# A change to a kernel

A Trainium2 kernel in raw Bass. Each change is traced through the code before it is run; then its result is given, and at the end why.

## The inputs

The reference program's inputs, by name, type and shape:

~~~text
x: float32 [16, 112, 256]
ctx_1024: float32 [16, 375, 256]
mask_Bx1xS2_ik1: int32 [16, 1, 375]
L0_xattn_Wq: float32 [256, 256]
L0_xattn_bq: float32 [256]
L0_xattn_Wk: float32 [256, 256]
L0_xattn_bk: float32 [256]
L0_xattn_Wv: float32 [256, 256]
L0_xattn_bv: float32 [256]
L0_xattn_Wo: float32 [256, 256]
L0_xattn_bo: float32 [256]
L0_xattn_g0: float32 [256]
L0_xattn_beta0: float32 [256]
L0_ffn_gate_w: float32 [256, 8]
L0_ffn_gate_b: float32 [8]
L0_ffn_rw1: float32 [8, 256, 512]
L0_ffn_rb1: float32 [8, 512]
L0_ffn_rw2: float32 [8, 256, 512]
L0_ffn_rb2: float32 [8, 512]
L0_ffn_rw3: float32 [8, 512, 256]
L0_ffn_rb3: float32 [8, 256]
L0_ffn_sw1: float32 [2, 256, 512]
L0_ffn_sb1: float32 [2, 512]
L0_ffn_sw2: float32 [2, 256, 512]
L0_ffn_sb2: float32 [2, 512]
L0_ffn_sw3: float32 [2, 512, 256]
L0_ffn_sb3: float32 [2, 256]
L1_xattn_Wq: float32 [256, 256]
L1_xattn_Wk: float32 [256, 256]
L1_xattn_Wv: float32 [256, 256]
L1_xattn_Wo: float32 [256, 256]
L1_ffn_W: float32 [256, 256]
L1_ffn_b: float32 [256]
L1_ffn_V_r: float32 [256, 32]
L1_ffn_C: float32 [256, 32]
~~~

## The kernel

This version passes the check below. Parts that the changes do not touch are left out, as marked.

~~~python
from contextlib import ExitStack
import concourse.bass as bass
from concourse import mybir
F32 = mybir.dt.float32
BF16 = mybir.dt.bfloat16
I32 = mybir.dt.int32
ALU = mybir.AluOpType
AX_X = mybir.AxisListType.X
ACT = mybir.ActivationFunctionType
P = 128
B, S, D = 16, 112, 256
K = 375
KC = 125
NKC = K // KC
KP = (NKC - 1) * KC + P
C = D // P
G = 4
NG = B // G
GS = G * S
E, SE, H = 8, 2, 512
HM = H // P
NH, HD = 16, 16
NT_E = B * S // P
REGION = B * S + P
ROWS = E * REGION + E * P
# ... lines 26 to 31 stand in the diff
TWO_MINUS_ONES = -1.0 - 0xBF80 / 2.0 ** 23
class Count:
    def __init__(self, turn=0, per=0, base=0):
        self.turn, self.per, self.base, self.n = turn, per, base, 0
    def __call__(self, n=1):
        self.n += n
        return self.now()
    def now(self):
        return self.turn * self.per + (self.base + self.n)
def wait_alone(eng, always, semaphore, value):
    value = eng.to_reg(value)
    eng.wait_ge(always, 1)
    eng.wait_ge(semaphore, value)
def first_layer(nc, ctx, stages, then, dram, x_res, xh_moe, weight1, weight2, slots, expert_row, row_base, weights, mhalf, ps, bank, ident, ones, tiles_ready, scattered, new_semaphore, pool_semaphore, block):
    def sb(name, shape, dt=F32):
        return ctx.enter_context(nc.sbuf_tensor(name, shape, dt))
# ... lines 48 to 50 left out
    (ctxT, ctxn, mask_i, drop, keep, sc, scm, probs, pT, uT, qT, xhT, xh), (wk1, wv1, cT, ka, kr, va), (sw1, sw2, sw3, gluT) = stages
    add = drop
    GE = G * E
    given = gluT[:].rearrange("p m t -> p (m t)")
# ... lines 55 to 57 left out
    cols = sb("cols", [P, 3, C])
    bqk = sb("bqk", [P, C])
# ... lines 60 to 66 stand in the diff
    gw = sb("gw", [P, C, E])
    gb = sb("gb", [S, E])
    sb12 = sb("sb12", [P, 2, SE * HM])
    sb3_b = sb("sb3_b", [S, SE, D])
# ... lines 71 to 79 left out
    rsum = sb("rsum", [S, G])
    rrec = sb("rrec", [S, G])
# ... lines 82 to 87 stand in the diff
    steps = sb("steps", [S, NT_E])
    tiles = sb("tiles", [S, NTILE])
# ... lines 90 to 100 left out
    both = sb("both", [S, G, E])
# ... lines 102 to 104 left out
    places = sb("places", [S, 2, B], I32)
    counts = sb("counts", [S, NG, E])
# ... lines 107 to 113 stand in the diff
    started = sb("started", [S, NTILE, SEG])
    begun = sb("begun", [S, NTILE])
# ... lines 116 to 122 left out
    behind, within = (started[:].rearrange("p t e -> p (t e)")[:, k * B * NTILE:(k + 1) * B * NTILE].rearrange("p (b t) -> p b t", b=B) for k in range(2))
# ... lines 124 to 127 left out
    s = {n: sem(n) for n in (
        "qk_in", "bias_in", "vo_in", "ident_in", "x_in0", "x_in1", "x_in2", "x_in3", "small_in", "wk1_in", "wv1_in", "shared_in", "route_in",
        "ctx_in0", "ctx_in1", "ctx_in2", "ctx_in3", "cT_in0", "cT_in1", "cT_in2", "k_out0", "k_out1", "v_out0", "v_out1",
# ... lines 131 to 137 stand in the diff
    NORMS = {("x", 0): 0, ("x", 1): 1, ("a", 0): 2, ("h", 0): 3, ("x", 2): 4, ("a", 1): 5, ("h", 1): 6, ("x", 3): 7,
             ("a", 2): 8, ("h", 2): 9, ("a", 3): 10, ("h", 3): 11}
    TURNS = {("x", 0): 0, ("x", 1): 1, ("h", 0): 2, ("x", 2): 3, ("h", 1): 4, ("x", 3): 5, ("h", 2): 6, ("h", 3): 7}
    U = SE * HM
    def up_in(i, m):
        if i == NG - 1:
            return (0, 1) if m % 2 else (4, 5)
# ... lines 145 to 150 stand in the diff
    experts, second = then(s)
    @block.sync
    def _(sp):
        def load_inputs(i):
            sp.dma_start(x_res[:, i * G:(i + 1) * G, :], dram["x"][i * G:(i + 1) * G].rearrange("b s d -> s b d")).then_inc(s[f"x_in{i}"], 16)
# ... lines 156 to 190 left out
        for dst, name in ((g0_b, "g0"), (beta_b, "beta0")):
            sp.dma_start(dst[:], dram[name].rearrange("(o n) -> o n", o=1).to_broadcast([S, D])).then_inc(s["small_in"], 16)
# ... lines 193 to 206 left out
        for dst, name in ((before, "before"), (iota, "iota"), (lower, "lower"), (steps, "steps"), (tiles, "tiles"), (region, "region"), (partition, "partition")):
# ... lines 208 to 243 left out
    def _(pool):
# ... lines 245 to 260 left out
        def power(what, i):
            pool.wait_ge(s["mv_ready"], NORMS[what, i] + 1)
            of, to = (mv_x, rstd_x) if what == "x" else (mv, rstd)
# ... lines 264 to 266 left out
        def add_bias(i):
            pool.wait_ge(s["sb3_ready"], 2)
            pool.wait_ge(s["xh1_ready"], (i + 1) * G)
            pool.tensor_tensor(x_res[:, i * G:(i + 1) * G, :], x_res[:, i * G:(i + 1) * G, :],
                               sb3_b[:, 0, :].unsqueeze(1).to_broadcast([S, G, D]), ALU.add).then_inc(s["sb3_added"], 1)
        pool.memset(ones[:], 1.0).then_inc(s["ones_ready"], 1)
        pool.memset(mhalf[:], -0.5).then_inc(s["pool"], 1)
        pool.wait_ge(s["x_in0"], 16)
# ... lines 275 to 287 left out
        pool.tensor_scalar(sb3_b[:, 0, :], sb3_b[:, 0, :], 1.0 / SE, None, ALU.mult).then_inc(s["sb3_ready"], 1)
# ... lines 289 to 294 left out
        for i in range(NG):
# ... lines 296 to 309 left out
            power("a", i)
            if i + 1 == NG:
# ... lines 312 to 318 stand in the diff
        for j in range(G):
            pool.wait_ge(s["p12_ps"], (NG - 1) * U + j + 1)
# ... lines 321 to 323 left out
        for e in range(E):
            if e % 2 == 0:
                pool.wait_ge(s["p12_ps"], (NG - 1) * U + G + e // 2 + 1)
            pool.indirect_dma_start(out=dram["xg"], out_offset=bass.IndirectOffsetOnAxis(ap=pads[:, e:e + 1], axis=0),
# ... lines 328 to 331 left out
    def _(v):
        V, done = nc.vector, s["dve"]
        n = Count()
        stat_at = [0] * G
        def mean_var(what, i, src):
            to = mv_x if what == "x" else mv
# ... lines 338 to 340 left out
            for j in range(G):
                v.wait_ge(done, n.now() - (G - 1 - j))
                if j < G - 1:
                    V.bn_aggr(to[:, j, :], stat[:, j, :])
                else:
                    V.bn_aggr(to[:, j, :], stat[:, j, :]).then_inc(s["mv_ready"], 1)
        def normalized(what, i, dst, sign):
# ... lines 348 to 350 left out
            for j in range(G):
                V.tensor_scalar(dst(j), x_res[:, i * G + j, :], of[:, j, 0:1], by[:, j:j + 1],
                                ALU.subtract, ALU.mult).then_inc(sign, 1)
# ... lines 354 to 365 left out
        def scores(b):
# ... lines 367 to 378 left out
            V.tensor_scalar(nmx[:, j:j + 1], mx[:, j:j + 1], -1.0, None, ALU.mult).then_inc(s["max_ready"], 1)
# ... lines 380 to 384 left out
        def o_out(b):
# ... lines 386 to 390 left out
            V.scalar_tensor_tensor(o_sb[:, j, :], bank[7][0:S, D:2 * D], rrec[:, j:j + 1], bo_b[:],
                                   ALU.mult, ALU.add).then_inc(s["o_read"], 1)
# ... lines 393 to 403 left out
        def centred(i):
            v.wait_ge(s["mv_ready"], NORMS["a", i] + 1)
            for j in range(G):
                V.scalar_tensor_tensor(o_sb[:, j, :], o_sb[:, j, :], mv[:, j, 0:1], g0_b[:], ALU.subtract, ALU.mult).then_inc(done, 1)
                n()
        def scaled(i, at):
            v.wait_ge(s["rstd_ready"], NORMS["a", i] + 1)
            v.wait_ge(s["beta_added"], i + 1)
            for j in range(G):
                v.wait_ge(done, at - (G - 1 - j))
                V.scalar_tensor_tensor(x_res[:, i * G + j, :], o_sb[:, j, :], rstd[:, j:j + 1], x_res[:, i * G + j, :],
                                       ALU.mult, ALU.add).then_inc(done, 1)
                n()
        def hidden_stats(i):
            v.wait_ge(done, n.now())
# ... lines 419 to 435 stand in the diff
            v.wait_ge(s["k1_ready"], b + 1)
            V.tensor_tensor(kr[:], ps[:, 2:4, 0:KP], ka[:, b % 2, 0, :, :], ALU.subtract).then_inc(s["k_read"], 1)
# ... lines 438 to 442 left out
        def keys(b):
            keys_read(b)
            keys_parted(b)
# ... lines 446 to 449 left out
        def gates_below_top(i):
            v.wait_ge(s["l_ps"], i + 1)
            V.tensor_tensor(logits[:], bank[7][0:S, 0:GE].rearrange("p (g e) -> p g e", g=G), over_tokens(gb[:]), ALU.add).then_inc(s["l_read"], 1)
            v.wait_ge(s["l_read"], i + 1)
            V.tensor_reduce(top[:], logits[:], axis=AX_X, op=ALU.max).then_inc(done, 1)
            v.wait_ge(done, n())
            V.tensor_tensor(gates[:], logits[:], wide(top[:]), ALU.subtract).then_inc(s["sub_ready"], 1)
        def gates_weighted(i):
            v.wait_ge(s["exp_ready"], i + 1)
            V.tensor_reduce(top[:], gates[:], axis=AX_X, op=ALU.add).then_inc(done, 1)
# ... lines 460 to 462 left out
            V.tensor_tensor(gates[:], gates[:], wide(top[:]), ALU.mult).then_inc(done, 1)
            n()
        def chosen(i, weight, one):
            weight, one = weight[:, i * G:(i + 1) * G], one[:, i * G:(i + 1) * G, :]
            v.wait_ge(done, n.now())
            V.tensor_reduce(weight, gates[:], axis=AX_X, op=ALU.max).then_inc(done, 1)
# ... lines 469 to 471 left out
            V.tensor_scalar(hit[:], hit[:], -float(E), float(E), ALU.mult, ALU.add).then_inc(done, 1)
# ... lines 473 to 475 left out
            V.tensor_reduce(index[:], cand[:], axis=AX_X, op=ALU.min).then_inc(done, 1)
# ... lines 477 to 479 left out
        def first_out(i):
            v.wait_ge(done, n.now())
            V.scalar_tensor_tensor(gates[:].rearrange("p b e -> p (b e)"), one1[:, i * G:(i + 1) * G, :].rearrange("p b e -> p (b e)"), -2.0,
                                   gates[:].rearrange("p b e -> p (b e)"), ALU.mult, ALU.add).then_inc(done, 1)
            n()
        def both_chosen(i):
            v.wait_ge(done, n.now())
            V.tensor_tensor(both[:], one1[:, i * G:(i + 1) * G, :], one2[:, i * G:(i + 1) * G, :], ALU.add).then_inc(s["both_ready"], 1)
        def slotted(i):
# ... lines 489 to 500 left out
            for k, one in enumerate((one1, one2)):
                V.tensor_tensor(cand[:], one[:, group, :], slot[:], ALU.mult).then_inc(done, 1)
                v.wait_ge(done, n())
                V.tensor_reduce(slot_f[:, k, group], cand[:], axis=AX_X, op=ALU.add).then_inc(done, 1)
# ... lines 505 to 512 left out
        def tiles_counted():
            V.memset(upto[:, 0, :], 0.0).then_inc(done, 1)
            v.wait_ge(done, n())
            V.tensor_tensor(over[:], counts[:].rearrange("p g e -> p (g e)").unsqueeze(2).to_broadcast([S, SEG, NT_E]),
                            steps[:].unsqueeze(1).to_broadcast([S, SEG, NT_E]), ALU.is_gt).then_inc(done, 1)
            v.wait_ge(done, n())
            V.tensor_reduce(upto[:, 1:, :].rearrange("p g e -> p (g e)"), over[:], axis=AX_X, op=ALU.add).then_inc(done, 1)
            v.wait_ge(done, n())
            V.tensor_tensor(ntile[:], upto[:, 1:, :], upto[:, 0:NG, :], ALU.subtract).then_inc(done, 1)
# ... lines 522 to 531 stand in the diff
            V.tensor_copy(first[:, SEG:], before_g[:, NG:]).then_inc(done, 1)
            n()
            n()
        def segments_begun():
            v.wait_ge(done, n.now())
            V.tensor_tensor(started[:], tiles[:].unsqueeze(2).to_broadcast([S, NTILE, SEG]),
                            first[:, 1:].unsqueeze(1).to_broadcast([S, NTILE, SEG]), ALU.is_ge).then_inc(done, 1)
            v.wait_ge(done, n())
            V.tensor_reduce(begun[:], started[:], axis=AX_X, op=ALU.add).then_inc(done, 1)
            n()
        def experts_of_tiles():
            V.tensor_reduce(wraps[:], started[:, :, E - 1::E], axis=AX_X, op=ALU.add).then_inc(done, 1)
            n()
            V.scalar_tensor_tensor(row_of[:], upto[:, 0:NG, :], float(P), region[0:S, :].unsqueeze(1).to_broadcast([S, NG, E]),
                                   ALU.mult, ALU.add).then_inc(done, 1)
            v.wait_ge(done, n())
            V.scalar_tensor_tensor(expert_f[:], wraps[:], -float(E), begun[:], ALU.mult, ALU.add).then_inc(done, 1)
            V.scalar_tensor_tensor(at_first[:, 0:SEG], first[:, 0:SEG], -float(P), row_of[:].rearrange("p g e -> p (g e)"),
                                   ALU.mult, ALU.add).then_inc(done, 1)
            V.tensor_scalar(at_first[:, SEG:], first[:, SEG:], -float(P), float(E * REGION), ALU.mult, ALU.add).then_inc(done, 1)
# ... lines 552 to 556 left out
        def rows_of_tiles():
            v.wait_ge(done, n.now())
            V.tensor_tensor(started[:], started[:], jump[:].unsqueeze(1).to_broadcast([S, NTILE, SEG]), ALU.mult).then_inc(done, 1)
            v.wait_ge(done, n())
            V.tensor_reduce(base_f[:], started[:], axis=AX_X, op=ALU.add).then_inc(done, 1)
            n()
        def moves_of_tiles():
            v.wait_ge(done, n.now())
            V.scalar_tensor_tensor(base_f[:], tiles[:], float(P), base_f[:], ALU.mult, ALU.add).then_inc(done, 1)
            v.wait_ge(done, n())
            V.tensor_copy(row_base[:], base_f[0:1, :]).then_inc(tiles_ready, 1)
            V.scalar_tensor_tensor(shift[:], tiles[:], float(P), base_f[:], ALU.mult, ALU.subtract).then_inc(done, 1)
            n()
        def tiles_behind(k):
            v.wait_ge(done, n.now())
# ... lines 572 to 608 left out
        v.wait_ge(s["fold_ps"], 4)
# ... lines 610 to 641 left out
        for i in range(1, NG):
# ... lines 643 to 646 left out
            scores(b + 2)
            scores(b + 3)
# ... lines 649 to 657 stand in the diff
                keys_parted(b)
            elif i == NG - 1:
                keys_parted(b - 1)
            glu(i - 1, 1)
# ... lines 662 to 684 left out
            at = n.now()
            glu(i - 1, 6)
            scaled(i, at)
# ... lines 688 to 690 left out
            glu(i - 1, 7)
            if i > 1:
                keys_parted(b)
# ... lines 694 to 705 stand in the diff
                    keys_parted(b + 3)
        i = NG - 1
        shared_out(i - 1, 0)
        keys(13)
        shared_out(i - 1, 1)
# ... lines 711 to 714 left out
        chosen(i, weight2, one2)
        both_chosen(i)
# ... lines 717 to 726 stand in the diff
        experts_of_tiles()
        glu(i, 2)
        rows_of_tiles()
        glu(i, 3)
        moves_of_tiles()
        tiles_behind(0)
        glu(i, 4)
        slots_of_outputs(0)
        glu(i, 5)
        tiles_behind(1)
        glu(i, 6)
# ... lines 738 to 752 stand in the diff
                a.wait_ge(s["T_ps"], TURNS[what, i] * C + (c + 1))
                A(dst[:, c, :], bank[6 + c][:, 0:GS], ACT.Copy).then_inc(s["T_ready"], 1)
        def queries(i):
            for m in range(C):
                a.wait_ge(s["q_ps"], i * C + (m + 1))
                A(qT[:, m, :], bank[4 + m][:, 0:GS], ACT.Identity, bias=bqk[:, m:m + 1]).then_inc(s["q_ready"], 1)
        def exps(b):
            j = b % G
            a.wait_ge(s["max_ready"], b + 1)
            A(probs[:, b % 2, :], scm[:, b % 2, :], ACT.Exp, bias=nmx[:, j:j + 1], accum_out=rsum[:, j:j + 1]).then_inc(s["p_ready"], 1)
        def p_out(b):
# ... lines 764 to 766 left out
            A(pT[:, b % 2, :], bank[6][0:KC, 0:NKC * S], ACT.Copy).then_inc(s["pT_ready"], 1)
        def silus(i, m):
            if i == 0 and m == 0:
                a.wait_ge(s["small_in"], 16 * 6)
            a.wait_ge(s["p12_ps"], i * U + (m + 1))
            if i or m >= 2:
                a.wait_ge(s["glu_ready"], i * U + (m - 1))
            A(silu[:, m % 2, :], bank[up_in(i, m)[0]][:, 0:GS], ACT.Silu, bias=sb12[:, 0, m:m + 1]).then_inc(s["silu_ready"], 1)
        def keys(b):
            a.wait_ge(s["k_ps"], b + 1)
            if b >= 2:
                a.wait_ge(s[f"k_out{b % 2}"], b // 2 * 16)
            A(ka[:, b % 2, 0, :, :], ps[:, 2:4, 0:KP], ACT.Copy).then_inc(s["k1_ready"], 1)
        def values(b):
            a.wait_ge(s["v_ps"], b + 1)
            if b >= 2:
                a.wait_ge(s[f"v_out{b % 2}"], b // 2 * 16)
# ... lines 784 to 789 stand in the diff
        exps(0)
        exps(1)
# ... lines 792 to 795 left out
        keys(0)
# ... lines 797 to 808 left out
        def gates_up(i):
            a.wait_ge(s["sub_ready"], i + 1)
            A(gates[:], gates[:], ACT.Exp).then_inc(s["exp_ready"], 1)
        for i in range(1, NG):
# ... lines 813 to 829 left out
            for m in range(4, U - 1):
                silus(i - 1, m)
            if i > 1:
                keys(b)
            else:
                values(b)
            silus(i - 1, U - 1)
            if i > 1 and b < NV:
# ... lines 838 to 849 stand in the diff
                    values(b + 3)
                else:
# ... lines 852 to 865 stand in the diff
        mm = nc.tensor.matmul
        def turn_over(what, i, src):
# ... lines 868 to 900 left out
        def gated(i):
# ... lines 902 to 906 left out
            last.then_inc(s["l_ps"], 1)
# ... lines 908 to 922 left out
        def o(b):
            t.wait_ge(s["uT_ready"], b + 1)
            for c in range(C):
                last = mm(bank[7][0:S, D:2 * D], uT[:, b % 2, c * S:(c + 1) * S], wvo[:, c, :], start=c == 0, stop=c == C - 1)
            last.then_inc(s["o_ps"], 1)
        def up(i, m, halves=range(2)):
            if m == 0 and 0 in halves:
                t.wait_ge(s["shared_in"], 48)
# ... lines 931 to 937 stand in the diff
                if i < NG - 1:
# ... lines 939 to 945 stand in the diff
            for k in halves:
                for c in range(C):
                    last = mm(bank[up_in(i, m)[k]][:, 0:GS], (sw1, sw2)[k][:, e, c, h * P:(h + 1) * P], x1T[:, c, :], start=c == 0, stop=c == C - 1)
            if 1 in halves:
                last.then_inc(s["p12_ps"], 1)
        def down(i, j, blocks=range(U)):
            b = i * G + j
            if 0 in blocks:
# ... lines 954 to 965 stand in the diff
            return ctxT[:, b, :, :] if b < G else cT[:, (b - G) % 3, :, :]
        def keys(b, halves=range(C)):
            if 0 in halves:
                if b < G:
                    t.wait_ge(s[f"ctx_in{b}"], 48)
                else:
                    t.wait_ge(s[f"cT_in{(b - G) % 3}"], ((b - G) // 3 + 1) * 16)
                t.wait_ge(s["k_read"], b)
                if b > G:
                    t.wait_ge(s["v_ready"], min(b, NV))
            for m in halves:
                for c in range(C):
                    last = mm(ps[:, 2 + m, 0:KP], wk1[:, c, m * P:(m + 1) * P], context_T(b)[:, c, :], start=c == 0, stop=c == C - 1)
            if C - 1 in halves:
                last.then_inc(s["k_ps"], 1)
        def values(b, chunks=range(NKC)):
            if 0 in chunks:
                if b < G:
                    t.wait_ge(s["v_ready"], b)
                else:
                    t.wait_ge(s["k_read"], b + 1)
            for k in chunks:
                for c in range(C):
                    last = mm(bank[values_in(b)[k // 2]][0:KC, (k % 2) * D:(k % 2 + 1) * D], context_T(b)[:, c, k * KC:(k + 1) * KC],
                              wv1[:, c, :], start=c == 0, stop=c == C - 1)
            if NKC - 1 in chunks:
                last.then_inc(s["v_ps"], 1)
        def positions(i):
# ... lines 994 to 996 left out
            mm(bank[6][:, GE:2 * GE], ones[0:S, :], row, start=True, stop=True).then_inc(s["pos_ps"], 1)
# ... lines 998 to 1001 left out
        last.then_inc(s["fold_ps"], 1)
# ... lines 1003 to 1006 left out
        last.then_inc(s["fold_ps"], 1)
        t.wait_ge(s["ident_in"], 16)
        inputs_over(0)
        t.wait_ge(s["bias_in"], 32)
# ... lines 1011 to 1014 left out
        for k in range(C):
            mm(bank[5][0:S, GS + C:GS + C + 1], rep[:, 0, k, :], cols[:, 0, k:k + 1], start=k == 0, stop=k == C - 1)
        for k in range(C):
            last = mm(bank[5][0:S, 0:D], rep[:, 0, k, :], wq_t[:, k, :], start=k == 0, stop=k == C - 1)
        last.then_inc(s["fold_ps"], 1)
        inputs_in(0)
        scores(0)
# ... lines 1022 to 1028 stand in the diff
        p_T(1)
        scores(3)
# ... lines 1031 to 1033 left out
        keys(0)
        t.wait_ge(s["wv1_in"], 16)
        values(0)
# ... lines 1037 to 1054 left out
        for i in range(1, NG):
# ... lines 1056 to 1063 left out
            t.wait_ge(s["l_read"], i)
# ... lines 1065 to 1085 left out
            t.wait_ge(s["glu_ready"], (i - 1) * U + 6)
            if i > 1:
                keys(b)
            else:
                values(b)
            up(i - 1, 7)
            if i > 1 and b < NV:
                values(b)
                down(i - 1, 0, range(U // 2))
                keys(b + 1)
                down(i - 1, 0, range(U // 2, U))
            else:
# ... lines 1098 to 1113 stand in the diff
                    values(b + 3)
                else:
                    inputs_in(i + 1)
                    keys(b + 3)
# ... lines 1118 to 1121 left out
        down(i - 1, 1)
        gated(i)
        keys(14, (0,))
# ... lines 1125 to 1131 stand in the diff
            up(i, m)
        for j in range(G - 1):
            down(i, j)
        experts["tensor_ahead"](t, 0)
        down(i, G - 1, range(U // 2))
        experts["tensor_ahead"](t, 1)
        down(i, G - 1, range(U // 2, U))
        t.wait_ge(s["k_read"], B)
# ... lines 1140 to 1146 stand in the diff
        return new_semaphore(name)
    rw1, rw2, rw3 = weights
    h1, h2, rows, rowsT, rb12, rb3, y, w12 = tensors
    s = {n: sem("c_" + n) for n in (
        "rows_in0", "rows_in1", "rT_ps", "rT_ready", "p1_ps", "p2_ps", "h1_ready", "silu_ready", "h2_ready",
        "glu_ready", "y_ps", "y_ready", "bias_in0", "bias_in1", "w1_ready", "w2_ready")}
# ... lines 1153 to 1155 left out
    LAST = NTILE - 1
    def y_bank(n):
        return bank[6 - n % 2]
    def sync(sp):
        sp.wait_ge(tiles_ready, 2)
        sp.wait_ge(scattered, 16 * (2 * B + E))
        def load_last_bias(n, e):
            if n >= 2:
                sp.wait_ge(s["y_ready"], n - 1)
            sp.dma_start(rb3[:, n % 2, :], dram["rb3"][bass.ds(e, 1), :].to_broadcast([P, D])).then_inc(s[f"rb3_in{n % 2}"], 16)
        behind = None
        for n in range(NTILE):
            q = n % 2
            at = sp.value_load(row_base[0:1, n:n + 1], min_val=0, max_val=ROWS - P)
            if n >= 2:
                sp.wait_ge(s["rT_ps"], n - 1)
            sp.dma_start(rows[:, q, :], xg[bass.ds(at, P), :]).then_inc(s[f"rows_in{q}"], 16)
# ... lines 1173 to 1175 left out
            sp.dma_start(rb12[:, q, :], dram["rb12"][bass.ds(e, 1), :].rearrange("o (p x) -> (o p) x", p=P)).then_inc(s[f"bias_in{q}"], 16)
            if n:
                load_last_bias(n - 1, behind)
            behind = e
# ... lines 1180 to 1188 left out
        V = nc.vector
# ... lines 1190 to 1204 left out
            V.tensor_tensor(h2[:, q, :], h1[:, q, :], h2[:, q, :], ALU.mult).then_inc(s["glu_ready"], 1)
# ... lines 1206 to 1218 left out
    def scalar(a, beside):
        A = nc.scalar.activation
# ... lines 1221 to 1223 left out
        def silu(n):
# ... lines 1225 to 1260 left out
    def tensor(t, beside, shared_read):
        mm = nc.tensor.matmul
# ... lines 1263 to 1274 left out
        def down(n, e):
            q = n % 2
            t.wait_ge(s["glu_ready"], n + 1)
            if n >= 2:
                t.wait_ge(s["y_ready"], n - 1)
            for m in range(HM):
                last = mm(y_bank(n)[:, 0:D], h2[:, q, m * P:(m + 1) * P], rw3[:, e, m, :], start=m == 0, stop=m == HM - 1)
            last.then_inc(s["y_ps"], 1)
# ... lines 1283 to 1298 left out
def second_layer(nc, tensors, first, routed, dram, out, x_res, weight1, weight2, slots, mhalf, ps, bank, ident, new_semaphore, pool_semaphore):
# ... lines 1300 to 1324 left out
    AHEAD, LAST = slice(0, G - 1), slice(G - 1, G)
# ... lines 1326 to 1333 left out
    PAIR = {("score", b, g): g % 2 for b in range(2) for g in range(8)}
# ... lines 1335 to 1337 left out
    for use in pair_uses():
# ... lines 1339 to 1442 left out
    def add_bias(pool, i):
        pool.wait_ge(s["xh_ready"], (NORMS["f", i] + 1) * G)
        pool.wait_ge(s["weights_in"], 16 * 6)
        for j in range(G):
            at = x_res[:, i * G + j, :]
# ... lines 1448 to 1546 left out
    def vector_beside(v, n, m):
# ... lines 1548 to 1564 left out
    def vector(v, n):
        V, done = nc.vector, s["dve"]
# ... lines 1567 to 1588 left out
        def attended(i, js=slice(0, G)):
            for j in range(js.start, js.stop):
                at, count = part_of("o", i, j)
                v.wait_ge(s["o_ps"], i * G + count)
                V.tensor_tensor(x_res[:, i * G + j, :], at, x_res[:, i * G + j, :], ALU.add).then_inc(s["x3_ready"], 1)
        def bias_added(js):
            v.wait_ge(s["xh_ready"], NORMS["f", NG - 1] * G + js.stop)
            v.wait_ge(s["weights_in"], 16 * 6)
            at = x_res[:, (NG - 1) * G + js.start:(NG - 1) * G + js.stop, :]
            V.tensor_tensor(at, at, bf_b[:].unsqueeze(1).to_broadcast([S, js.stop - js.start, D]), ALU.add).then_inc(s["bl_added"], 1)
        def results(i, js=slice(0, G)):
# ... lines 1600 to 1603 left out
            for j in range(js.start, js.stop):
                at, count = part_of("f", i, j)
# ... lines 1606 to 1668 left out
    def query_out(a, i, m, at):
# ... lines 1670 to 1672 left out
        nc.scalar.activation(qr[:, m, :], at[:, 0:GS], ACT.Copy, scale=0.25).then_inc(s["q1_ready"], 1)
    def chunk_out(a, what, i, c, at):
        a.wait_ge(s["T_ps"], TN + TURNS[what, i] * C + (c + 1))
        nc.scalar.activation(xhT[:, c, :], at[:, 0:GS], ACT.Copy).then_inc(s["T_ready"], 1)
# ... lines 1677 to 1679 left out
    def load_queries(a, i):
        a.wait_ge(s["q_out"], (i + 1) * 16)
        parts = qscr[i].rearrange("s (d g) x -> d s (g x)", d=HD)
        for r in range(3):
            two = parts[:, 0:2, :] if r == 2 else parts[:, r + 1:r + 2, :].to_broadcast([HD, 2, NH * GS])
# ... lines 1685 to 1691 stand in the diff
        if 3 <= m < 6:
            dst, name = ((vrT, "vr_t"), (cfT, "cf_t"), (wf, "wf_t"))[m - 3]
            a.dma_start(dst[:], dram[name].rearrange("(c p) n -> p c n", p=P) if dst is wf else dram[name]).then_inc(s["weights_in"], 16)
        elif 6 <= m < 8:
            dst, name = ((wq1, "wq1_t"), (wo1, "wo1_t"))[m - 6]
            a.dma_start(dst[:], dram[name].rearrange("(c p) n -> p c n", p=P)).then_inc(s["weights_in"], 16)
        elif m == 8:
            a.dma_start(bf_b[:], dram["bf"].rearrange("(o n) -> o n", o=1).to_broadcast([S, D])).then_inc(s["weights_in"], 16)
# ... lines 1700 to 1716 left out
    def scalar(a):
        A = nc.scalar.activation
        def late_values(b):
# ... lines 1720 to 1722 left out
            A(va[:, b - NV, 2, :, 0:HD], bank[hi][0:KC, 0:D].rearrange("p (h d) -> p h d", d=HD), ACT.Copy).then_inc(s["v_ready"], 1)
# ... lines 1724 to 1726 left out
        def ahead_turned(k, banks):
            for c in range(C):
                a.wait_ge(s["T_ps"], TAIL + k + c + 1)
                A(xhL[:, c, 0:AHEAD.stop * S], banks[c][:, 0:AHEAD.stop * S], ACT.Copy).then_inc(s["T_ready"], 1)
# ... lines 1731 to 1835 left out
    def tensor(t):
        mm = nc.tensor.matmul
# ... lines 1838 to 1892 left out
        def outputs(b, q):
            t.wait_ge(s["p_ready"], (b * 4 + q) * NKC + NKC)
            for k in range(NKC):
                for h in range(QUAD):
                    values = vt[0:KC, b % 2] if b < NV else va[:, b - NV]
# ... lines 1898 to 2025 left out
        def project_part(what, js, w):
            for j in range(js.start, js.stop):
                at = o_of(PAIR["product", what, NG - 1], j) if j < LAST.start else bank[4][0:S, 0:D]
# ... lines 2029 to 2078 left out
            "vector_beside": vector_beside, "scalar_beside": scalar_beside, "tensor_beside": tensor_beside}
def build_program(nc, dram, outs):
    with ExitStack() as ctx, ExitStack() as semaphores:
        def sb(name, shape, dt=F32):
            return ctx.enter_context(nc.sbuf_tensor(name, shape, dt))
# ... lines 2084 to 2087 left out
        ps = ctx.enter_context(nc.psum_tensor("ps", [P, 8, 512], F32))
        bank = [ps[:, k, :] for k in range(8)]
        ident = sb("ident", [P, P])
        ones = sb("ones", [P, P])
        x_res = sb("x_res", [S, B, D])
# ... lines 2093 to 2100 left out
        dram = dict(dram)
        for name, shape, dt in (
                ("xg", [ROWS, D], F32), ("yscr", [NTILE * P, D], F32), ("kscr", [B, 3, P, C * KP], BF16),
                ("vscr", [B, P, NKC * NH * (HD + 1)], F32), ("qscr", [NG, 3, P, C * GS], BF16)):
            dram[name] = nc.dram_tensor(name, shape, dt, kind="Internal").ap()
        with ExitStack() as lent:
            own = named(lent, (
# ... lines 2108 to 2113 left out
        with ExitStack() as lent:
            attention = named(lent, (
                ("ctxT", [P, G, C, KP], F32), ("ctxn", [KC, G, NKC, D], F32), ("mask_i", [S, 2, K], I32), ("drop", [S, G, K], F32),
                ("keep", [S, G, K], F32), ("sc", [S, 2, K], F32), ("scm", [S, 2, K], F32), ("probs", [S, 2, K], F32),
                ("pT", [KC, 2, NKC * S], F32), ("uT", [P, 2, C * S], F32), ("qT", [P, C, GS], F32), ("xhT", [P, C, GS], F32),
# ... lines 2119 to 2123 left out
        weights = named(ctx, (("rw1", [P, E, C, H], F32), ("rw2", [P, E, C, H], F32), ("rw3", [P, E, HM, D], F32)))
# ... lines 2125 to 2131 stand in the diff
                ("h1", [P, 2, H], F32), ("h2", [P, 2, H], F32),
                ("rows", [P, 2, D], F32), ("rowsT", [P, 2, C * P], F32), ("rb12", [P, 2, 2 * HM], F32), ("rb3", [P, 2, D], F32),
                ("y", [P, 2, D], F32)))
            ahead = named(ctx, (
                ("wq1", [P, C, D], F32), ("wo1", [P, C, D], F32), ("wf", [P, C, D], F32), ("vrT", [32, D], F32), ("cfT", [32, D], F32),
                ("bf_b", [S, D], F32), ("identb", [P, P], BF16), ("d_stat", [S, G, 6], F32), ("d_mv", [S, G, 2], F32),
                ("d_rstd", [S, G], F32), ("yg", [S, G, 2, D], F32), ("d_xh", [S, G, D], F32), ("d_xhT", [P, C, GS], F32),
                ("qa", [P, 3, C, GS], BF16), ("qr", [P, C, GS], F32), ("kst_0", [P, NH, KP], BF16),
                ("qst_0", [P, NH, GS], BF16), ("d_wv1", [P, C, D], F32), ("cT_0", [P, C, KP], F32)))
            experts, routed = routed_experts(nc, of_experts + [w12], dram, expert_row, row_base, weights, first["rw_in"], ps, bank, ident, always,
# ... lines 2142 to 2145 left out
        first_layer(nc, lent, (attention, projected, (sw1, sw2, sw3, gluT)), then, dram, x_res, xh_moe, weight1, weight2,
                    slots, expert_row, row_base, weights, mhalf, ps, bank, ident, ones, tiles_ready, scattered, sem, sem, block)
def lay_out(inputs):
# ... lines 2149 to 2165 left out
    out["lower"] = np.tile(np.tril(np.ones((E, E), np.float32), -1), (S, 1, 1))
# ... lines 2167 to 2169 left out
    out["tiles"] = np.tile(np.arange(NTILE, dtype=np.float32), (S, 1))
# ... lines 2171 to 2178 left out
def kernel(**inputs):
# ... lines 2180 to 2184 left out
    dram = {name[3:]: nc.dram_tensor(name, a.shape, mybir.dt.from_np(a.dtype), kind="ExternalInput").ap()
# ... lines 2186 to 2190 left out
~~~

## The check

Each version is built for the chip and then run in the instruction-level simulator with its race detector on. The run must end, and the outputs must be finite and agree with the reference within bounds. A version can fail by a data race, a semaphore race, a deadlock, NaN or inf, wrong values, a read of memory that it has not written, or a refusal by the build. The simulator fills memory that was never written with NaN and refuses most reads of bytes that still belong to an earlier tile. The race detector takes semaphore waits and drains, with what follows from them, as order. Queue order serves between TensorE's matmuls and transposes, except in the row-tile case below; on another engine it does not order a compute instruction's write after an earlier compute instruction's read, whatever the distance. It also counts as data races, when nothing orders them, two engines on one PSUM bank and 32-partition quadrant, reads included; two matmuls from different row tiles of one tiling mode into one bank and quadrant; and two Pool instructions in which different Q7 cores both read or both write the same 16 partitions, the cores being counted from each operand's start partition. A wait on an engine's compute instruction covers its earlier compute instructions. Most reads of SBUF or PSUM bytes last written under another tensor's name are refused, padding included.

## Change 1, to the kernel above

~~~diff
--- before.py
+++ after.py
@@ -26,6 +26,9 @@
 DONE = tuple((2 * (i + 1) * GS + E * (P - 1)) // P for i in range(NG))
 NTILE = DONE[-1]
 SEG = NG * E
+EXTRA = P - S
+PAIR_TILES = GS * 2 // P
+SHARED = (0, G - 1, PAIR_TILES, PAIR_TILES + G - 1, 2 * PAIR_TILES)
 NV = 10
 EPS = 1e-5
 NEG = -1e9
@@ -60,7 +63,8 @@
     wqbk = sb("wqbk", [S, D])
     rep = sb("rep", [P, 2, C, S])
     cb = sb("cb", [S, 1])
-    bo_row = sb("bo_row", [1, D])
+    extra = sb("extra", [P, 2, D])
+    bo_row = extra[0:1, 1, :]
     bo_b = sb("bo_b", [S, D])
     g0_b = sb("g0_b", [S, D])
     beta_b = sb("beta_b", [S, D])
@@ -82,6 +86,7 @@
     o_sb = sb("o_sb", [S, G, D])
     x1T = sb("x1T", [P, C, GS])
     silu = sb("silu", [P, 2, GS])
+    spread = rep[:].rearrange("p k c t -> p (k c t)")[0:S, 0:D]
     iota = sb("iota", [S, E])
     before = sb("before", [S, S])
     lower = sb("lower", [S, E, E])
@@ -107,7 +112,7 @@
     over = sb("over", [S, SEG, NT_E])
     upto = sb("upto", [S, NG + 1, E])
     ntile = sb("ntile", [S, NG, E])
-    prod = sb("prod", [S, NG, E, E])
+    prod = over[:].rearrange("p g t -> p (g t)")[:, 0:NG * E * E].rearrange("p (g e f) -> p g e f", g=NG, e=E)
     before_e = sb("before_e", [S, NG, E])
     before_g = sb("before_g", [S, NG + 1])
     first = sb("first", [S, SEG + 1])
@@ -131,7 +136,7 @@
         "rw_in", "zeros_ready", "idle_rows", "pads_ready", "ones_ready", "dve", "pool", "rep_ready", "fold_ps", "folded", "sb3_ready",
         "mv_ready", "rstd_ready", "xh_ready", "xh1_ready", "T_ps", "T_ready", "q_ps", "q_ready", "offsets_ready",
         "s_ps", "s_read", "keep_ready", "kept", "max_ready", "p_ready", "pT_ps", "pT_ready", "u_ps", "uT_ready", "o_ps", "o_read",
-        "l_ps", "l_read", "p12_ps", "silu_ready", "glu_ready", "sh_ps", "sh_read", "sb3_added", "beta_added",
+        "l_ps", "l_read", "p12_ps", "silu_ready", "glu_ready", "sh_ps", "sh_read", "extra_ready", "sb3_added", "beta_added",
         "k_ps", "k1_ready", "k_read", "k2_ready", "k3_ready", "v_ps", "v_ready", "va_ready",
         "sub_ready", "exp_ready", "both_ready", "pos_ps", "pos_read", "slots_ready")}
     s.update({n: pool_semaphore(n) for n in ("mask_in0", "mask_in1", "mask_in2", "mask_in3")})
@@ -145,6 +150,19 @@
         return (2, 3) if m in (1, 3, 5) else (0, 1)
     def down_in(i, j):
         return (4 if i == NG - 1 else 0) + j % 2
+    extra_out = s["x_in0"], s["x_in1"]
+    def shared_tiles(i):
+        return SHARED[i + 1] - SHARED[i]
+    def load_spread(eng, i, j):
+        d = SHARED[i] + j
+        eng.wait_ge(s["extra_ready"], d + 1)
+        if d == PAIR_TILES:
+            eng.wait_ge(s["glu_ready"], (i - 1) * U + U)
+        at = d % PAIR_TILES * EXTRA
+        eng.dma_start(spread[at:at + EXTRA, :], extra[S:P, d % 2, :]).then_inc(extra_out[d % 2], 16)
+    def extra_free(eng, d):
+        if d >= 2:
+            eng.wait_ge(extra_out[d % 2], 16 + d // 2 * 16)
     def values_in(b):
         return (0, 1) if b < G else (2, 3)
     ctx.close()
@@ -312,7 +330,7 @@
                 scatter(i - 1, range(2, G))
             power("h", i)
             if 1 <= i < NG - 1:
-                pool.wait_ge(s["sh_read"], (i - 1) * G + 2)
+                pool.wait_ge(s["sh_read"], SHARED[i - 1] + 2)
                 add_beta(pool, i + 1)
                 scatter(i - 1)
         add_bias(NG - 1)
@@ -419,17 +437,50 @@
             mean_var("h", i, lambda j: x_res[:, i * G + j, :])
         def hidden_normalized(i):
             normalized("h", i, lambda j: xh_moe[:, i * G + j, :], s["xh1_ready"])
-        def glu(i, m):
+        def carry(i):
+            v.wait_ge(s["sh_ps"], SHARED[i])
+            V.tensor_copy(gluT[:].rearrange("p m (j t) -> p m j t", t=P)[:, :, :, S:P],
+                          gluT[:, :, (G - 1) * P:(G - 1) * P + G * EXTRA].rearrange("p m (j t) -> p m j t", t=EXTRA)).then_inc(done, 1)
+            n()
+        def glu(i, m, carried=0):
             v.wait_ge(s["silu_ready"], i * U + (m + 1))
-            if i and m == 0:
-                v.wait_ge(s["sh_ps"], i * G)
-            V.scalar_tensor_tensor(gluT[:, m, :], bank[up_in(i, m)[1]][:, 0:GS], sb12[:, 1, m:m + 1], silu[:, m % 2, :],
-                                   ALU.add, ALU.mult).then_inc(s["glu_ready"], 1)
+            if m == 0:
+                if i % 2:
+                    v.wait_ge(done, carried)
+                elif i:
+                    v.wait_ge(s["sh_ps"], SHARED[i])
+            def part(to, first, tokens, width, sign=False):
+                at = slice(first, first + tokens)
+                op = V.scalar_tensor_tensor(to, bank[up_in(i, m)[1]][:, at].rearrange("p (j t) -> p j t", t=width), sb12[:, 1, m:m + 1],
+                                            silu[:, m % 2, at].rearrange("p (j t) -> p j t", t=width), ALU.add, ALU.mult)
+                if sign:
+                    op.then_inc(s["glu_ready"], 1)
+            slots_of = gluT[:, m, :].rearrange("p (j t) -> p j t", t=P)
+            if i % 2:
+                part(slots_of[:, :, 0:S], 0, GS, S, True)
+            else:
+                own, last = (G - 1) * S, (G - 1) * EXTRA
+                part(slots_of[:, 0:G - 1, 0:S], 0, own, S)
+                part(slots_of[:, 0:G - 1, S:P], own, last, EXTRA)
+                part(gluT[:, m, (G - 1) * P:(G - 1) * P + G * EXTRA].rearrange("p (j t) -> p j t", t=EXTRA), own + last, S - last, EXTRA, True)
         def shared_out(i, j):
             b = i * G + j
             v.wait_ge(s["sb3_added"], i + 1)
-            v.wait_ge(s["sh_ps"], b + 1)
+            v.wait_ge(s["sh_ps"], SHARED[i] + j + 1)
             V.scalar_tensor_tensor(x_res[:, b, :], bank[down_in(i, j)][0:S, 0:D], 1.0 / SE, x_res[:, b, :], ALU.mult, ALU.add).then_inc(s["sh_read"], 1)
+        def extra_kept(i, j):
+            d = SHARED[i] + j
+            v.wait_ge(s["sh_ps"], d + 1)
+            extra_free(v, d)
+            V.tensor_copy(extra[P - 32:P, d % 2, :], bank[down_in(i, j)][P - 32:P, 0:D]).then_inc(s["extra_ready"], 1)
+        def spread_out(q):
+            b = 2 * q * G + G - 1
+            tiles = (q + 1) * PAIR_TILES
+            v.wait_ge(extra_out[0], 16 + (tiles + 1) // 2 * 16)
+            v.wait_ge(extra_out[1], 16 + tiles // 2 * 16)
+            v.wait_ge(s["sb3_added"], 2 * q + 1)
+            V.scalar_tensor_tensor(x_res[:, b, :], spread, 1.0 / SE, x_res[:, b, :], ALU.mult, ALU.add).then_inc(done, 1)
+            n()
         def keys_read(b):
             if b:
                 v.wait_ge(s["k3_ready"], b)
@@ -522,10 +573,10 @@
             V.tensor_reduce(before_g[:], upto[:], axis=AX_X, op=ALU.add).then_inc(done, 1)
             n()
             v.wait_ge(done, n())
-            V.tensor_tensor(prod[:], lower[:].unsqueeze(1).to_broadcast([S, NG, E, E]),
+            V.tensor_tensor(prod, lower[:].unsqueeze(1).to_broadcast([S, NG, E, E]),
                             ntile[:].unsqueeze(2).to_broadcast([S, NG, E, E]), ALU.mult).then_inc(done, 1)
             v.wait_ge(done, n())
-            V.tensor_reduce(before_e[:], prod[:], axis=AX_X, op=ALU.add).then_inc(done, 1)
+            V.tensor_reduce(before_e[:], prod, axis=AX_X, op=ALU.add).then_inc(done, 1)
             v.wait_ge(done, n())
             V.tensor_tensor(first[:, 0:SEG].rearrange("p (g e) -> p g e", e=E), before_e[:],
                             before_g[:, 0:NG].unsqueeze(2).to_broadcast([S, NG, E]), ALU.add).then_inc(done, 1)
@@ -649,9 +700,11 @@
             u_out(b)
             o_out(b)
             output_stat(b)
+            if i == NG - 1:
+                spread_out(0)
             if i == 1:
                 keys_read(b)
-            glu(i - 1, 0)
+            glu(i - 1, 0, n.now() if i == 1 else carried)
             u_out(b + 1)
             gates_weighted(i - 1)
             if i == 1:
@@ -694,12 +747,21 @@
             hidden_normalized(i)
             if i + 1 < NG:
                 input_normalized(i + 1)
-                shared_out(i - 1, 0)
-                keys(b + 1)
-                shared_out(i - 1, 1)
-                shared_out(i - 1, 2)
-                keys(b + 2)
-                shared_out(i - 1, 3)
+                if i % 2:
+                    keys(b + 1)
+                    shared_out(i - 1, 0)
+                    shared_out(i - 1, 1)
+                    keys(b + 2)
+                    shared_out(i - 1, 2)
+                    carry(i)
+                    carried = n.now()
+                else:
+                    shared_out(i - 1, 0)
+                    keys(b + 1)
+                    shared_out(i - 1, 1)
+                    shared_out(i - 1, 2)
+                    keys(b + 2)
+                    shared_out(i - 1, 3)
                 offsets(i + 1)
                 keys_read(b + 3)
                 if b + 3 < NV:
@@ -717,10 +779,11 @@
         slotted(i)
         keys(14)
         shared_out(i - 1, 2)
-        shared_out(i - 1, 3)
+        carry(i)
+        carried = n.now()
         rows_behind()
         tiles_counted()
-        glu(i, 0)
+        glu(i, 0, carried)
         keys(15)
         glu(i, 1)
         segments_begun()
@@ -738,15 +801,20 @@
         slots_of_outputs(1)
         glu(i, 7)
         for j in range(G):
+            extra_kept(i, j)
             shared_out(i, j)
-        experts["vector"](v, lambda m: second["vector_beside"](v, n, m))
+        def beside(m):
+            if m == 3:
+                spread_out(1)
+            second["vector_beside"](v, n, m)
+        experts["vector"](v, beside)
         second["vector"](v, n)
     @block.scalar
     def _(a):
         A = nc.scalar.activation
         a.dma_start(wq_t, dram["wq_t"].rearrange("(c p) n -> p c n", p=P)).then_inc(s["qk_in"], 16)
         a.dma_start(cols[:], dram["qkv_bias"]).then_inc(s["bias_in"], 16)
-        a.dma_start(bo_row[:], dram["bo"].rearrange("(o n) -> o n", o=1)).then_inc(s["bias_in"], 16)
+        a.dma_start(bo_row, dram["bo"].rearrange("(o n) -> o n", o=1)).then_inc(s["bias_in"], 16)
         a.dma_start(ident[:], dram["identity"]).then_inc(s["ident_in"], 16)
         def turned_over(what, i, dst):
             for c in range(C):
@@ -784,6 +852,12 @@
             lo, hi = values_in(b)
             A(va[0:KC, b % 2, 0:2, :, 0:HD], bank[lo][0:KC, :].rearrange("p (c h d) -> p c h d", c=2, d=HD), ACT.Copy)
             A(va[0:KC, b % 2, 2, :, 0:HD], bank[hi][0:KC, 0:D].rearrange("p (h d) -> p h d", d=HD), ACT.Copy).then_inc(s["v_ready"], 1)
+        def extra_out(i, j):
+            d = SHARED[i] + j
+            a.wait_ge(s["sh_ps"], d + 1)
+            extra_free(a, d)
+            A(extra[P - 32:P, d % 2, :], bank[down_in(i, j)][P - 32:P, 0:D], ACT.Copy).then_inc(s["extra_ready"], 1)
+            load_spread(a, i, j)
         turned_over("x", 0, xhT)
         a.wait_ge(s["folded"], 3)
         queries(0)
@@ -838,12 +912,17 @@
                 values(b)
             if i + 1 < NG:
                 keys(b + 1)
+                extra_out(i - 1, 0)
+                if i % 2 == 0:
+                    extra_out(i - 1, 1)
                 if b + 1 < NV:
                     values(b + 1)
+                extra_out(i - 1, 2 - i % 2)
                 keys(b + 2)
                 turned_over("x", i + 1, xhT)
                 if b + 2 < NV:
                     values(b + 2)
+                extra_out(i - 1, 3 - i % 2)
                 if b + 3 < NV:
                     keys(b + 3)
                     queries(i + 1)
@@ -852,14 +931,24 @@
                     queries(i + 1)
                     keys(b + 3)
         keys(13)
+        extra_out(NG - 2, 0)
         turned_over("h", NG - 1, x1T)
+        extra_out(NG - 2, 1)
         gates_up(NG - 1)
         keys(14)
+        extra_out(NG - 2, 2)
         silus(NG - 1, 0)
         keys(15)
         for m in range(1, U):
             silus(NG - 1, m)
-        experts["scalar"](a, second["scalar_beside"])
+        load_spread(a, NG - 1, 0)
+        load_spread(a, NG - 1, 1)
+        def beside(a, m):
+            if m == 1:
+                load_spread(a, NG - 1, 2)
+                load_spread(a, NG - 1, 3)
+            second["scalar_beside"](a, m)
+        experts["scalar"](a, beside)
         second["scalar"](a)
     @block.tensor
     def _(t):
@@ -931,7 +1020,8 @@
                 if i == NG - 1:
                     t.wait_ge(s["s_read"], B)
                 else:
-                    t.wait_ge(s["sh_read"], i * G)
+                    t.wait_ge(s["sh_read"], SHARED[i])
+                    t.wait_ge(s["extra_ready"], SHARED[i])
                 if i == 0:
                     t.wait_ge(s["v_ready"], G)
             elif m == 1:
@@ -939,7 +1029,8 @@
                     t.wait_ge(s["k_read"], (i + 1) * G + (i == 0))
                     t.wait_ge(s["v_ready"], min((i + 1) * G, NV))
                 else:
-                    t.wait_ge(s["sh_read"], i * G)
+                    t.wait_ge(s["sh_read"], SHARED[i])
+                    t.wait_ge(s["extra_ready"], SHARED[i])
             elif m > 1:
                 t.wait_ge(s["glu_ready"], i * U + (m if i < NG - 1 and m == U - 1 else m - 1))
             e, h = divmod(m, HM)
@@ -954,12 +1045,13 @@
                 if j < 2:
                     t.wait_ge(s["glu_ready"], i * U + (U if i < NG - 1 else U - 1))
                 else:
-                    t.wait_ge(s["sh_read"], b - 1)
+                    t.wait_ge(s["sh_read"], SHARED[i] + j - 1)
+                    t.wait_ge(s["extra_ready"], SHARED[i] + j - 1)
             for m in blocks:
                 if i == NG - 1 and m == U - 1:
                     t.wait_ge(s["glu_ready"], i * U + U)
                 e, h = divmod(m, HM)
-                last = mm(bank[down_in(i, j)][0:S, 0:D], gluT[:, m, j * S:(j + 1) * S], sw3[:, e, h, :], start=m == 0, stop=m == U - 1)
+                last = mm(bank[down_in(i, j)][:, 0:D], gluT[:, m, j * P:(j + 1) * P], sw3[:, e, h, :], start=m == 0, stop=m == U - 1)
             if U - 1 in blocks:
                 last.then_inc(s["sh_ps"], 1)
         def context_T(b):
@@ -1022,7 +1114,7 @@
         scores(1)
         for k in range(C):
             mm(bank[2][0:S, D:2 * D], rep[:, 1, k, :], wo[:, k, :], start=k == 0, stop=False)
-        mm(bank[2][0:S, D:2 * D], ones[0:1, 0:S], bo_row[:], start=False, stop=True).then_inc(s["fold_ps"], 1)
+        mm(bank[2][0:S, D:2 * D], ones[0:1, 0:S], bo_row, start=False, stop=True).then_inc(s["fold_ps"], 1)
         p_T(0)
         scores(2)
         u(0)
@@ -1098,16 +1190,21 @@
                 keys(b + 1)
                 down(i - 1, 0)
             if i + 1 < NG:
-                down(i - 1, 1)
-                values(b + 1)
-                down(i - 1, 2)
+                if i % 2:
+                    values(b + 1)
+                    down(i - 1, 1)
+                else:
+                    down(i - 1, 1)
+                    values(b + 1)
+                    down(i - 1, 2)
                 keys(b + 2)
                 t.wait_ge(s["pos_read"], i)
                 inputs_over(i + 1)
-                down(i - 1, 3, range(U // 2))
+                behind = shared_tiles(i - 1) - 1
+                down(i - 1, behind, range(U // 2))
                 if b + 2 < NV:
                     values(b + 2)
-                down(i - 1, 3, range(U // 2, U))
+                down(i - 1, behind, range(U // 2, U))
                 if b + 3 < NV:
                     keys(b + 3)
                     inputs_in(i + 1)
@@ -1125,7 +1222,6 @@
         keys(14, (1,))
         down(i - 1, 2)
         positions(i)
-        down(i - 1, 3)
         up(i, 0)
         keys(15)
         for m in range(1, U):
@@ -1140,7 +1236,7 @@
         t.wait_ge(s["v_ready"], NV)
         t.wait_ge(s["slots_ready"], NG)
         t.wait_ge(s["rw_in"], 3 * 16 * E)
-        experts["tensor"](t, second["tensor_beside"], lambda: t.wait_ge(s["sh_read"], B))
+        experts["tensor"](t, second["tensor_beside"], lambda: t.wait_ge(s["sh_read"], SHARED[NG]))
         second["tensor"](t)
 def routed_experts(nc, tensors, dram, expert_row, row_base, weights, weights_in, ps, bank, ident, always, tiles_ready, scattered, new_semaphore, pool_semaphore):
     def sem(name):
@@ -1685,7 +1781,7 @@
             a.dma_start(qst[i % 2][r:DEPTH:3, :, :].rearrange("p h t -> p (h t)"), two).then_inc(s[f"qs_in{i % 2}"], 16)
     def scalar_beside(a, m):
         if m == 3:
-            a.wait_ge(first["sh_read"], B)
+            a.wait_ge(first["sh_read"], SHARED[NG])
             for q in range(2):
                 a.wait_ge(s[f"k_out{q}"], B // 2 * 16)
                 a.wait_ge(s[f"v_out{q}"], NV // 2 * 16)
@@ -2125,7 +2221,7 @@
         lent = ExitStack()
         sw1, sw2, xh_moe, sw3, gluT = named(lent, (
             ("sw1", [P, SE, C, H], F32), ("sw2", [P, SE, C, H], F32), ("xh_moe", [S, B, D], F32), ("sw3", [P, SE, HM, D], F32),
-            ("gluT", [P, SE * HM, GS], F32)))
+            ("gluT", [P, SE * HM, G * P], F32)))
         def then(first):
             (w12,) = named(ctx, (("w12", [P, 2, C, H], F32),))
             of_experts = named(ctx, (
~~~

### Trace

1. Hunks in order.
- Constants: EXTRA = 16, PAIR_TILES = 896 // 128 = 7, SHARED = (0, 3, 7, 10, 14).
- `extra` [P, 2, D] is new; `bo_row` becomes `extra[0:1, 1, :]`.
- `spread` is a view of `rep`, [112, 256] out of 448 columns.
- `prod` becomes a view of `over`, 256 elements.
- New semaphore `extra_ready`.
- In `first_layer`: `extra_out = s["x_in0"], s["x_in1"]`, `shared_tiles`, `load_spread`, `extra_free`.
- Pool: the `sh_read` wait becomes SHARED[i-1] + 2.
- Vector: `carry`, a split `glu`, `shared_out` waits, `extra_kept`, `spread_out`.
- Vector: `prod` used without `[:]`; `spread_out(0)` and the `carried` argument; reordered `shared_out`; `carry(3)`; `extra_kept` in the tail; `spread_out(1)` at m == 3.
- Scalar: `bo_row` DMA; a function `extra_out(i, j)` inside the scalar block; its calls; four `load_spread` calls for group 3.
- Tensor: `up` and `down` waits on `sh_read` and `extra_ready`; `down` writes 128 partitions from `gluT[:, m, j*P:(j+1)*P]`; the `bo_row` matmul; fewer `down` calls; the final wait SHARED[4] = 14.
- `scalar_beside` waits for `sh_read` 14; `gluT` grows to 512 columns.

2. Does the scalar block's `def extra_out` replace the tuple? It is a local of `_(a)`. `load_spread`, `extra_free` and `spread_out` close over the name in `first_layer`, so they still index the tuple of semaphores. Closed.

3. Counts. `down` calls: i=1 gives (0,0), (0,1), behind = 2; i=2 gives (1,0..3); i=3 gives (2,0), (2,1), (2,2); the tail gives (3,0..3). So `sh_ps` reaches 3, 7, 10, 14. `shared_out` runs 3, 4, 3 and 4 times. Scalar `extra_out` for i=1: j = 0, then 2-1 = 1, then 3-1 = 2; for i=2: 0, 1, 2, 3; after the loop (2,0..2); Vector `extra_kept` (3,0..3). `extra_ready` reaches 14. All match SHARED.

4. Data layout. Even group: the 336 tokens of batches 0..2 go to columns 0:112 of slots 0..2; tokens 336:384 go to columns 112:128; tokens 384:448 (S - last = 64) go to columns 384:448. `carry` copies 384:448 into columns 112:128 of slots 0..3, that is 112:128, 240:256, 368:384, 496:512, disjoint from its source. The odd `glu` then fills 0:112 of all four slots, including 384:496. All 512 columns are written before `down(1,3)`. `spread` row offsets d % 7 * 16 cover 0..112 in token order. Batch b is 3 for q=0 and 11 for q=1. Values agree.

5. `carry(1)` against TensorE reads: it waits for `sh_ps` 3, the last `down` of group 0. Its read of 384:448, written by `glu(0, 7)`, is ordered because `down` waits for `glu_ready` 8. `glu(1, 0)` overwrites the source after `done >= carried`; `carried` is set at the end of i=1. `down(1, j)` reads the carried columns behind `glu_ready` 16, which covers the earlier `carry`. `glu(2, 0)` waits for `sh_ps` 7. These close.

6. DMA semaphores. `x_in0` and `x_in1` stand at 16 after the input loads. d=0 brings `x_in0` to 32 and d=1 brings `x_in1` to 32. `extra_free(2)` waits 32, d=3 waits 32 on `x_in1`, d=13 waits 16 + 96 = 112 after d = 1..11 (six DMAs). `spread_out(0)`: 80 (d = 0, 2, 4, 6) and 64 (d = 1, 3, 5). `spread_out(1)`: 128 and 128. One DMA is in flight per semaphore, since each next `extra_ready` follows `extra_free`. The earlier waits for 16 precede everything causally.

7. `spread` reuse. Writes at d=7 must follow `spread_out(0)`: `load_spread(2, 0)` waits for `glu_ready` (2-1)*8+8 = 16. `spread_out(0)` stands at i=3 before `glu(2, 0)`, which gives `glu_ready` 17. `glu_ready` 16 comes from `glu(1, 7)`, issued in iteration i=2, before `spread_out(0)`. That wait alone does not cover the read. The other wait is `extra_ready` 8, from Scalar's copy after `sh_ps` 8, which is `down(2, 0)`, which waits for `glu_ready` 2*8+8 = 24. That follows `spread_out(0)` on VectorE and covers it. The suspicion closes through `down`. The last reads of `rep`, the fold matmuls, precede `sh_ps` 1.

8. PSUM sharing. The Trainium skill, "PSUM — Partial Sum Buffer", states that two engines on one bank and 32-partition quadrant collide, reads against reads included. `shared_out` on VectorE reads `bank[down_in(i, j)][0:S, 0:D]`, partitions 0..111, which reach quadrant 3 (96..127). Scalar `extra_out` reads `bank[down_in(i, j)][P - 32:P, 0:D]`, partitions 96..127 of the same bank. Is there an order between them?
- `extra_out(0, 0)` waits for `sh_ps` 1 only; `extra_free` is idle for d=0. It has no `sh_read` wait.
- `shared_out(0, 0)` waits for `sb3_added` 1 and `sh_ps` 1. It has no `extra_ready` wait.

9. Indirect order for d=0, bank 0. Scalar at i=1 runs `keys(5)`, `extra_out(0,0)`, `values(5)`, `extra_out(0,1)`, `keys(6)`. Vector runs `keys(5)`, `shared_out(0,0)`, `shared_out(0,1)`, `keys(6)`. Vector `keys(5)` waits for `k1_ready` 6, raised by Scalar's `keys(5)` copy, which precedes `extra_out(0,0)`; it does not cover it. The body of `keys_parted` is partly left out, and Scalar raises nothing printed between those two instructions. In the other direction `extra_out(0,0)` learns only of `k_ps` 6 and `sh_ps` 1, both TensorE events. `down(0,0)` cannot depend on its own reader. TensorE `keys(5)` waits for `k_read` 5 and `v_ready` 5, both earlier. `sb3_added` comes from Pool and depends on `xh1_ready`, raised before. No printed wait orders the two reads of bank 0, quadrant 3. This is a bank conflict by the check's rule.

10. The same at d=1, bank 1: `extra_out(0,1)` follows `values(5)`, which waits for `v_ps` 6. TensorE `values(5)` waits for `k_read` 6, raised in `keys_read(5)` before `shared_out(0,1)`. `shared_out(0,1)` is again unordered with the Scalar copy. For group 3 both reads are on VectorE, `extra_kept` then `shared_out`, so no conflict arises there.

11. Legality. The Scalar copy starts at partition 96 on both sides with 32 partitions, fp32. `glu` parts have one PSUM tensor input and three-dimensional patterns. `down` now has M = 128 and N = 256. `carry` is a four-dimensional copy with 8 × 4 × 16 elements on both sides. `bo_row` on partition 0 is disjoint from partitions 96..127. The `extra` copy covers 96..127 before the DMA reads 112..127.

12. `prod` over `over`: `over` holds 32 × 14 = 448 elements, 256 are needed. The write follows waits on `done` after the reduce that read `over`. Closed.

13. Space. `extra` adds 2048 bytes less the old 1024 of `bo_row`, `gluT` adds 8 × 64 × 4 = 2048, `prod` frees 1024. Net about 2 KiB; the total cannot be formed from the printed lines, and neither can the use of `given`.

14. Deadlock. `down(0,2)` waits for `sh_read` 1 and `extra_ready` 1; both follow `keys(5)`, which TensorE issued earlier. `down(3,2)` waits for 11, from `extra_kept(3,0)` and `shared_out(3,0)`. `extra_kept(3,2)` needs the d=10 DMA, issued by Scalar after its last `silus`. `spread_out(1)` at m=3 needs the loads Scalar issues at m=1. No cycle appears.

15. Weighing. Counts, layout and semaphore values agree. The fault that holds on every schedule is steps 8 to 10: ScalarE's `extra_out(0, 0)` and VectorE's `shared_out(0, 0)` read bank 0, quadrant 3, with no wait between them, first in iteration i=1. A refusal for space is possible but not shown. The forecast is a data race, a PSUM bank conflict.

Verdict before the run: it fails with a data race (chance of passing: 7 in 100).

### Result

The version failed with a data race.

~~~text
PsumBankConflict: PSUM bank conflict (core 0): Activation READ(ps) and the earlier DVE READ(ps) both use PSUM bank 0, partitions 96-127, and nothing orders them: the earlier instruction is DVE instruction #253 and engine Activation is only synchronized with DVE instructions through #241.
Prior Instruction I-2942 : DVE TensorScalarPtr wait:S[sh_ps]>=1 out=[dt.float32@x_res_set:[[4096, 112], [1, 256]]] in=[dt.float32@ps_set:[[4096, 112], [1, 256]], 0.5, dt.float32@x_res_set:[[4096, 112], [1, 256]]] op0=AluOpType.mult reverse0=False op1=AluOpType.add reverse1=False apply_transpose=False is_tensor_scalar_addr=False is_scalar_tensor_tensor=True is_tensor_tensor_scan=False negate_second_output=False  update:S[sh_read]++1
Current Instruction I-4917 : ACT Activation wait:S[sh_ps]>=1 out=[dt.float32@extra_set+49152:[[512, 32], [1, 256]]] in=[dt.float32@ps_set+393216:[[4096, 32], [1, 256]], 0, 1, 0] func=ActivationFunctionType.Copy  update:S[extra_ready]++1
~~~

## Trying a fix

Steps 8 and 9 of the trace found this: DVE #253 (I-2942) is `shared_out(0, 0)`, I-4917 is `extra_out(0, 0)`, both behind `sh_ps` 1. One reader must await the other; `sh_read` serves all ten ScalarE copies, the bank 1 pairs of step 10 included.

~~~diff
--- before.py
+++ after.py
@@ -855,5 +855,5 @@
         def extra_out(i, j):
             d = SHARED[i] + j
-            a.wait_ge(s["sh_ps"], d + 1)
+            a.wait_ge(s["sh_read"], d + 1)
             extra_free(a, d)
             A(extra[P - 32:P, d % 2, :], bank[down_in(i, j)][P - 32:P, 0:D], ACT.Copy).then_inc(s["extra_ready"], 1)
~~~

`sh_read` d + 1 comes from the matching `shared_out`, itself behind `sh_ps` d + 1, so the copy follows both the matmul and VectorE's read. The new risk is a deadlock: in the printed orders each `shared_out` needs only `keys` copies that ScalarE issues earlier. Left-out lines, the space lent to later tensors and a fault hidden behind this one remain possible, but passing is likelier. Chance of passing: 80 in 100.

The patched version passed the check.

The run confirms the order for all ten copies in the simulator; the patched version was not run on a chip. The patch cures the fault and gives up the freedom of ScalarE's copies to run before VectorE's reads. "needs only `keys` copies" is false: `shared_out` also waits for `sb3_added` and `sh_ps`, and from `j` = 2 on the `down` behind `sh_ps` waits for `extra_ready`, which earlier ScalarE copies raise for groups 0 to 2.

## Why change 1 failed

The rule that decides the case comes from the Trainium skill, "PSUM — Partial Sum Buffer": two engines on one bank and 32-partition quadrant collide, reads against reads included. A shared wait on TensorE's semaphore puts no order between them.

In the original kernel `down` wrote only partitions 0..111, and no printed ScalarE line reads its result.

On a chip the results would suffer whenever the two reads overlap in time (not run): the skill reports `PSUM_COLLISION`, status 1004, and mostly wrong data for colliding readers.

The trace in hindsight. Step 8 decided it, and holds.

Step 9 overstates: "learns only of `k_ps` 6 and `sh_ps` 1". ScalarE's `keys(5)` also waits for `k_out1` 32; the message shows that this does not order the pair. Step 9 rested in part on the left-out `keys_parted`, and step 6's "precede everything causally" on left-out waits.

Step 10's conflict on bank 1 was not reached in the failing run; the patched version orders that pair by the same line. The build's acceptance settles step 13's space doubt. The patched version keeps the layout and semaphore values of steps 3 to 6, which supports those in the simulator. There ScalarE's copy for d = 7 waits for `sh_read` 8, raised by `shared_out(2, 0)`, which VectorE issues after `spread_out(0)`. That orders the reuse of `spread` directly, so step 7's chain through `down` was not itself tested.

To carry over. When a change adds an access to PSUM on another engine, compare it with the other engines' accesses, reads and writes alike, by bank and 32-partition quadrant. A shared wait on the producer's semaphore does not order the readers against each other.
